# A change to a kernel

A Trainium2 kernel in raw Bass. Each change is traced through the code before it is run; then its result is given, and at the end why.

## The inputs

From the reference program:

~~~python
kernel_name = 'mk_gnn_preln_d4_gnn_r16_4f8170'
~~~

The reference program's inputs, by name, type and shape:

~~~text
x: float32 [625, 512]
src: int32 [20000]
dst: int32 [20000]
edge_attr_4: float32 [20000, 4]
edge_attr_64: float32 [20000, 64]
edge_attr_8: float32 [20000, 8]
edge_type_8: int32 [20000]
edge_weight: float32 [20000]
L0_gnn_W: float32 [512, 1024]
L0_gnn_b: float32 [512]
L1_gnn_basis0: float32 [4, 512, 512]
L1_gnn_comp0: float32 [8, 4]
L1_gnn_bias0: float32 [512]
L1_gnn_loop0: float32 [512, 512]
L1_gnn_basis1: float32 [4, 512, 512]
L1_gnn_comp1: float32 [8, 4]
L1_gnn_bias1: float32 [512]
L1_gnn_loop1: float32 [512, 512]
L2_gnn_W_up0: float32 [128, 128]
L2_gnn_W_up1: float32 [128, 128]
L2_gnn_W_mlp1: float32 [8, 64]
L2_gnn_W_mlp2: float32 [64, 64]
L2_gnn_W_mlp3: float32 [64, 64]
L2_gnn_W_mlp4: float32 [64, 512]
L2_gnn_W_out0: float32 [256, 128]
L2_gnn_W_out1: float32 [256, 128]
L3_gnn_W1: float32 [1088, 512]
L3_gnn_b1: float32 [512]
L3_gnn_W2: float32 [512, 512]
L3_gnn_b2: float32 [512]
L3_gnn_W3: float32 [1024, 512]
L3_gnn_b3: float32 [512]
L3_gnn_W4: float32 [512, 512]
L3_gnn_b4: float32 [512]
L3_gnn_gamma: float32 [512]
L3_gnn_beta: float32 [512]
~~~

## The kernel

This version passes the check below. Parts that the changes do not touch are left out, as marked.

~~~python
import numpy as np
import concourse.bass as bass
from concourse import mybir
from contextlib import ExitStack
FP32 = mybir.dt.float32
BF16 = mybir.dt.bfloat16
FP16 = mybir.dt.float16
I32 = mybir.dt.int32
U32 = mybir.dt.uint32
ALU = mybir.AluOpType
ACT = mybir.ActivationFunctionType
AX = mybir.AxisListType
P = 128
NODES, D, EDGES = 625, 512, 20000
NB, BN = 5, 125
EP = 125
EC = EDGES // EP
# ... lines 18 to 22 left out
NT = NG * TG
RECORD = 80
A64, A8, SMALL, SRC, DST = 0, 64, 72, 77, 78
Y, WEIGHT = 0, 4
RELS, BASES = 8, 4
MUL, HID = 128, 64
CELL = 16
BUCKETS = NB * (P // CELL)
PAIR = 2 * P
NI = (EDGES + NB * (PAIR - 1)) // PAIR + NB * (P // CELL - 1)
NI += (2 - NI) % 4
# ... lines 34 to 40 stand in the diff
NAMED = 0x3F80
SILU_2MOM = 1.679177
EPS = 1e-5
LIMIT = 20.0
# ... lines 45 to 47 left out
class Program:
    def __init__(self, nc, args, out):
        self.nc, self.inp, self.out = nc, args, out
        self.keep = ExitStack()
    def sb(self, name, shape, dt=FP32, ctx=None):
        return (ctx or self.keep).enter_context(self.nc.sbuf_tensor(name, shape, dt))
def constants(pg):
    nc = pg.nc
    pg.iota_free = pg.sb("iota_free", [P, P])
    pg.iota_src = pg.sb("iota_src", [P, PW], FP16)
    pg.iota_lane = pg.sb("iota_lane", [P, PT], BF16)
    pg.iota16 = pg.sb("iota16", [P, P], BF16)
    pg.lane_no = pg.sb("lane_no", [P, 1])
    pg.ident = pg.sb("ident", [P, P])
    pg.ones = pg.sb("ones", [P, P])
    pg.ident16 = pg.sb("ident16", [P, P], BF16)
    pg.before = pg.sb("before", [P, P])
    pg.ones16 = pg.sb("ones16", [P, 1], BF16)
    pg.ln2 = pg.sb("ln2", [P, 1])
    pg.log_bias = pg.sb("log_bias", [P, 1])
    pg.share_bias = pg.sb("share_bias", [P, 1])
    pg.record = pg.sb("slot_record", [P, NT, 4])
    pg.src_row = pg.sb("src_row", [P, NT], U32)
    pg.dst_in_block = pg.sb("dst_in_block", [P, NT])
    pg.block_of_tile = pg.sb("block_of_tile", [P, NT])
    pg.block_of_group = pg.sb("block_of_group", [1, NG], I32)
    pg.slot_row = pg.sb("slot_row", [EP, EC], U32)
    pg.x = pg.sb("x", [BN, NB, D])
    pg.x_stats = pg.sb("x_stats", [BN, NB, 6])
    pg.h_room = pg.sb("h", [P, NB, D])
    pg.h = pg.h_room[0:BN, :, :]
    pg.hT = pg.sb("hT", [P, D // P, NODES])
    pg.iota_twice = pg.hT[:, :, :].rearrange("p f n -> p (f n)")[:, PT:2 * PT].bitcast(BF16)\
        .rearrange("p (t j) -> p t j", j=2)
    pg.sorted = nc.dram_tensor("sorted_records", [NT * P, RECORD], FP32).ap()
    pg.pair_keep, pg.pair_once = ExitStack(), ExitStack()
    pg.pairs = pg.sb("pairs", [P, NB, COEFS + 1, PW], ctx=pg.pair_keep)
    pg.edge_record = pg.sb("edge_record", [P, LANDED, RECORD], ctx=pg.pair_keep)
    pg.last_ends = pg.sb("last_ends", [EP, EARLY - FIRST, 2], ctx=pg.pair_keep)
    pg.pair_src = pg.sb("pair_src", [P, PT], ctx=pg.pair_once)
    pg.pair_cell = pg.sb("pair_cell", [P, PT, CELL], BF16, pg.pair_once)
    pg.pair_high = pg.sb("pair_high", [P, PT, COEFS + 1], BF16, pg.pair_once)
    pg.pair_rest = pg.sb("pair_rest", [P, PT, COEFS], FP16, pg.pair_once)
    pg.pair_lane = pg.sb("pair_lane", [EP, EC], BF16, pg.pair_once)
    pg.pair_tile = pg.sb("pair_tile", [EP, EC], BF16, pg.pair_once)
    pg.key_part = pg.sb("key_part", [EP, 2, EC], FP16, pg.pair_once)
    pg.weight_part = pg.sb("weight_part", [EP, 3, EC], ctx=pg.pair_once)
    pg.weight_16 = pg.sb("edge_weight_16", [EP, 2, EC], BF16, pg.pair_once)
    pg.late_ends = pg.sb("late_ends", [EP, FIRST, 2], ctx=pg.pair_once)
    pg.column_of_item = pg.sb("column_of_item", [1, NI], I32, pg.pair_once)
    room = pg.pairs[:, :, :, :].rearrange("p s n d -> p (s n d)")
    late, rank, empty = (EC - EARLY) * RECORD, EC * BUCKETS, NT * RECORD // 5
    pg.late_record = room[0:EP, 0:late].rearrange("p (j r) -> p j r", r=RECORD)
    pg.bucket_rank = room[0:EP, late:late + rank].rearrange("p (b j) -> p b j", j=EC)
    pg.blank = room[:, late + rank:late + rank + empty]
    halves = room[0:EP, late + rank + empty:late + rank + empty + rank].bitcast(BF16)
    pg.first_in_row = halves[:, 0:rank].rearrange("p (b j) -> p b j", j=EC)
    pg.bucket_mine = halves[:, rank:2 * rank].rearrange("p (b j) -> p b j", j=EC)
    used = late + rank + empty + rank
    pg.bucket_slot = room[0:EP, used:used + rank].rearrange("p (b j) -> p b j", b=BUCKETS)
    pg.emptied = pg.keep.enter_context(nc.semaphore("emptied"))
# ... lines 109 to 114 stand in the diff
        @block.gpsimd
        def _(pool):
            nc.gpsimd.iota(pg.iota_free[:, :], [[1, P]], base=0, channel_multiplier=0,
# ... lines 118 to 131 left out
            nc.gpsimd.memset(pg.ones[:, :], 1.0).then_inc(filled, 1)
# ... lines 133 to 137 left out
            nc.gpsimd.affine_select(out=pg.before[:, :], in_=pg.ones[:, :], compare_op=ALU.is_gt, fill=0.0,
                                    base=0, pattern=[[1, P]], channel_multiplier=-1)
def place_edges(pg):
    nc = pg.nc
    with ExitStack() as ctx:
        edge_values = pg.h_room[0:EP, :, :].rearrange("p b d -> p (b d)")[:, 0:14 * EC].rearrange("p (n j) -> p n j", j=EC)
        src, rel, dst, block_of, in_block, sub, low, weight, key1, slot, unit = (edge_values[:, n, :] for n in range(11))
        in_block_i, sub_i, low_i = (edge_values[:, n, :].bitcast(I32) for n in range(11, 14))
        ints = pg.sb("ints", [EP, 3, EC], I32, ctx)
        bucket = pg.sb("bucket", [EP, EC], BF16, ctx)
        bucket_no = pg.sb("bucket_no", [P, BUCKETS], BF16, ctx)
        keep, mine = pg.first_in_row, pg.bucket_mine
        rank, late, blank = pg.bucket_rank, pg.late_record, pg.blank
        weight_16 = pg.weight_16
        key_part_i = pg.sb("key_part_i", [EP, 3, EC], I32, ctx)
# ... lines 153 to 178 left out
        sem = {n: ctx.enter_context(nc.semaphore(n)) for n in
# ... lines 180 to 182 left out
        records = pg.inp["edge_floats"].rearrange("(p j) r -> p j r", j=EC)
        def over_buckets(x, buckets):
            return x.rearrange("p (a j) -> p a j", a=1).broadcast_to([EP, buckets, EC])
        def over_j(x):
            return x.rearrange("p (b a) -> p b a", a=1).broadcast_to([EP, x.shape[1], EC])
        @block.sync
        def _(sp):
            sp.dma_start(ints[:, 1, :], pg.inp["dst"].rearrange("(p j) -> p j", j=EC)).then_inc(sem["dst_in"], 16)
            for n, name in ((0, "src"), (2, "edge_type_8")):
                sp.dma_start(ints[:, n, :], pg.inp[name].rearrange("(p j) -> p j", j=EC)).then_inc(sem["ints_in"], 16)
            sp.dma_start(pg.edge_record[0:EP, 0:EARLY, :], records[:, 0:EARLY, :]).then_inc(sem["record_in"], 16)
            sp.dma_start(late[:, :, :], records[:, EARLY:EC, :]).then_inc(sem["record_in"], 16)
# ... lines 195 to 199 left out
            sp.dma_start(pg.x[:, :, :], pg.inp["x"].rearrange("(b p) d -> p b d", p=BN)).then_inc(pg.x_in, 16)
            sp.wait_ge(sem["ints_in"], 32)
        @block.gpsimd
        def _(pool):
# ... lines 204 to 219 left out
            nc.gpsimd.tensor_copy(pg.block_of_tile[:, :].rearrange("p (g k) -> p g k", k=TG),
                                  group_blk[:, :].rearrange("p (g a) -> p g a", a=1).broadcast_to([P, NG, TG]))
# ... lines 222 to 227 left out
        def _(act):
            def fill(to, value):
                parts, size = to.shape
                return nc.scalar.activation(to, pg.ones[0:parts, 0:1].broadcast_to([parts, size]), ACT.Copy,
                                            scale=float(value))
            fill(keep[:, :, :].rearrange("p b j -> p (b j)"), 1.0).then_inc(sem["kept"], 1)
            act.wait_ge(sem["kept"], 1)
            fill(keep[:, :, 0], 0.0).then_inc(sem["kept"], 1)
# ... lines 236 to 240 left out
            nc.scalar.copy(weight[:, 0:EARLY], pg.edge_record[0:EP, 0:EARLY, SMALL + WEIGHT])
            nc.scalar.copy(weight[:, EARLY:EC], late[:, :, SMALL + WEIGHT]).then_inc(sem["weight_read"], 1)
# ... lines 243 to 250 left out
            for ends, at in ((pg.edge_record[0:EP, 0:EARLY, SRC:SRC + 2], slice(0, EARLY)),
                             (pg.late_ends, slice(EARLY, EARLY + FIRST)), (pg.last_ends, slice(EARLY + FIRST, EC))):
                nc.scalar.copy(ends[:, :, 0], ints[:, 0, at])
                nc.scalar.activation(ends[:, :, 1], ints[:, 1, at], ACT.Identity, bias=pg.ones[0:EP, 0:1])
        @block.tensor
        def _(pe):
            pe.wait_ge(sem["rows_counted"], 1)
            nc.tensor.matmul(row_ps[0:EP, 0:BUCKETS], pg.before[0:EP, 0:EP], in_row[:, :], start=True, stop=True)
            nc.tensor.matmul(row_ps[:, 64:64 + BUCKETS], pg.ones[0:EP, :], in_row[:, :],
# ... lines 260 to 264 left out
        def _(dve):
# ... lines 266 to 289 left out
            link(nc.vector.tensor_tensor_scan(out=rank[:, :, :].rearrange("p b j -> p (b j)"),
                                              data0=keep[:, :, :].rearrange("p b j -> p (b j)"),
                                              data1=mine[:, :, :].rearrange("p b j -> p (b j)"),
                                              initial=0.0, op0=ALU.mult, op1=ALU.add))
            nc.vector.tensor_copy(in_row[:, :], rank[:, :, EC - 1]).then_inc(sem["rows_counted"], 1)
# ... lines 295 to 314 left out
            nc.vector.tensor_tensor(group_past[:, :, :],
                                    group_no[:, :].rearrange("p (a g) -> p a g", a=1).broadcast_to([P, NB - 1, NG]),
                                    last_group[:, 0:NB - 1].rearrange("p (b a) -> p b a", a=1)
                                    .broadcast_to([P, NB - 1, NG]), ALU.is_ge).then_inc(sem["group_compared"], 1)
# ... lines 319 to 322 left out
            link(nc.vector.tensor_tensor(start[:, :].rearrange("p (b s) -> p b s", s=8),
                                         begin[:, :].rearrange("p (b s) -> p b s", s=8),
                                         block_base[:, :].rearrange("p (b a) -> p b a", a=1)
                                         .broadcast_to([P, NB, 8]), ALU.add))
# ... lines 327 to 369 left out
def order_pairs(pg):
    nc = pg.nc
    names_ps = pg.pair_once.enter_context(nc.psum_tensor("pair_names_ps", [P, 512], FP32))
    pg.names = names_ps[:, :].bitcast(BF16)[:, 0:PW]
    x_mv = pg.sb("x_mv", [BN, NB, 2], ctx=pg.pair_once)
    x_sd = pg.sb("x_sd", [BN, NB], ctx=pg.pair_once)
    pg.x_rs = pg.sb("x_rs", [BN, NB], ctx=pg.pair_once)
    pg.x_nmr = pg.sb("x_nmr", [BN, NB], ctx=pg.pair_once)
    with ExitStack() as ctx:
        TWOS = BATCH // 2
        lane_hot = pg.sb("pair_lane_hot", [EP, 2, TWOS, P, 2], BF16, ctx)
        BATCHES, WAITED = EC // BATCH, 4
        CLEARED = (EC - EARLY) * RECORD + EC * BUCKETS
        pairs = pg.pairs[:, :, :, :].rearrange("p s n d -> p (s n d)")
        HOTS = pairs.shape[1] - (3 * P + PT) * BATCH
        weight_hot = pairs[0:EP, HOTS:HOTS + 2 * P * BATCH].bitcast(BF16)\
            .rearrange("p (s c q l j) -> p s c q l j", s=2, c=2, q=TWOS, l=P)
        rest_hot = pairs[0:EP, HOTS + 2 * P * BATCH:HOTS + 3 * P * BATCH].bitcast(BF16)\
            .rearrange("p (s j l) -> p s j l", s=2, j=BATCH)
        tile_hot = pairs[0:EP, HOTS + 3 * P * BATCH:].bitcast(BF16)\
# ... lines 390 to 401 left out
        pg.minus_src = room_T[:, PT * COEFS:PT * (COEFS + 1)]
# ... lines 403 to 412 left out
        lanes_hot, keys_hot, weights_hot, rests_hot, free, zeroed, placed, comp_in, chain = (
            ctx.enter_context(nc.semaphore(n)) for n in (
                "pair_lanes_hot", "pair_keys_hot", "pair_weights_hot", "pair_rests_hot", "pair_hot_free", "pair_zeroed", "pair_placed",
                "pair_comp_in", "pair_chain"))
        names_made, masks_made, terms_made, terms_read, coefs_made, high_early, high_late = (
            ctx.enter_context(nc.semaphore(f"pair_{n}")) for n in (
# ... lines 419 to 423 left out
        x_chain, x_var, x_root = (ctx.enter_context(nc.semaphore(f"x_{n}")) for n in ("chain", "var", "root"))
        block = ctx.enter_context(nc.Block())
        @block.sync
        def _(sp):
# ... lines 428 to 431 left out
            sp.wait_ge(pg.x_in, 16)
        @block.gpsimd
        def _(pool):
            nc.gpsimd.memset(zero[:, :], 0.0).then_inc(zeroed, 1)
# ... lines 436 to 443 stand in the diff
            pe.wait_ge(zeroed, 1)
            def column(n):
                return slots_ps[:, n // 2, (n % 2) * PT:(n % 2 + 1) * PT]
# ... lines 447 to 467 left out
            last.then_inc(placed, 1)
# ... lines 469 to 471 left out
            for n in range(RELS):
                for m in range(2):
                    pe.wait_ge(terms_made, 2 * n + m + 1)
                    nc.tensor.matmul(coef_ps[:, m, 0:2 * PT], pg.ident[:, :],
                                     terms[:, m, :, :].rearrange("p n t -> p (n t)"),
# ... lines 477 to 482 stand in the diff
                act.wait_ge(free, i + 1)
                for j in range(BATCH):
                    last = nc.scalar.activation(rest_hot[:, i % 2, j, :], lane_hot[:, i % 2, j // 2, :, j % 2], ACT.Copy,
                                                scale=pg.weight_part[:, 2, bass.ds(BATCH * i + j, 1)])
                last.then_inc(rests_hot, 1)
# ... lines 488 to 495 stand in the diff
                for m in range(2):
                    if k >= 1:
                        act.wait_ge(terms_read, 2 * k + m - 1)
                    for n in range(2):
                        at = r * BASES + 2 * m + n
                        last = nc.scalar.activation(terms[:, m, n, :], masks[:, r, :], ACT.Copy, scale=comp[:, 1, at:at + 1])
# ... lines 502 to 505 left out
            act.wait_ge(x_var, 1)
            nc.scalar.sqrt(x_sd[:, :], x_sd[:, :]).then_inc(x_root, 1)
# ... lines 508 to 513 left out
        def _(dve):
# ... lines 515 to 519 left out
            def over(x, size):
                return x.rearrange("p (q a j) -> p q a j", a=1, j=2).broadcast_to([EP, TWOS, size, 2])
            def numbers(size):
                return pg.iota_twice[0:EP, 0:size, :].rearrange("p (a l) j -> p a l j", a=1)\
                    .broadcast_to([EP, TWOS, size, 2])
# ... lines 525 to 541 left out
            link(nc.vector.tensor_copy(lane_i[:, :], pg.lane_no[:, :]))
            for sb in range(NB):
                last = nc.vector.tensor_scalar(named_i[:, sb:sb + 1], lane_i[:, :], NAMED + sb * BN, None, ALU.add)
            link(last)
# ... lines 546 to 551 stand in the diff
            link(nc.vector.scalar_tensor_tensor(out=key[:, :], in0=slots_ps[:, 0, 0:PT], scalar=1024.0,
                                                in1=key[:, :], op0=ALU.mult, op1=ALU.add))
            nc.vector.tensor_tensor(weight[:, :], weight[:, :], slots_ps[:, 1, PT:2 * PT], ALU.add)
            link(nc.vector.tensor_scalar(key_i[:, :], key[:, :], -1.0, 0.0, ALU.add, ALU.max))
# ... lines 556 to 580 left out
            nc.vector.tensor_tensor(pg.pair_cell[:, :, :],
                                    low[:, :].rearrange("p (t a) -> p t a", a=1).broadcast_to([P, PT, CELL]),
                                    pg.iota16[:, 0:CELL].rearrange("p (a d) -> p a d", a=1)
                                    .broadcast_to([P, PT, CELL]), ALU.is_equal)
            dve.wait_ge(masks_made, RELS)
            for m in range(2):
                for k, r in enumerate(RELS_IN_ORDER[1:]):
                    for n in range(2 * m, 2 * m + 2):
                        c = comp[:, 0, r * BASES + n:r * BASES + n + 1]
                        last = nc.vector.scalar_tensor_tensor(out=coef[:, n, :], in0=masks[:, r, :], scalar=c,
                                                              in1=coef[:, n, :], op0=ALU.mult, op1=ALU.add)
                    if k == RELS - 2:
# ... lines 593 to 609 stand in the diff
            nc.vector.scalar_tensor_tensor(out=pg.x_nmr[:, :], in0=x_mv[:, :, 0], scalar=-1.0, in1=pg.x_rs[:, :],
                                           op0=ALU.mult, op1=ALU.mult)
            for n, (made, m) in enumerate(((high_early, 0), (high_late, 0), (high_late, 1), (high_early, 1))):
# ... lines 613 to 615 left out
                nc.vector.tensor_tensor(pg.pair_rest[:, :, at], early_coefs(m) if early else later_coefs(m),
                                        pg.pair_high[:, :, at], ALU.subtract)
def scatter_records(pg, columns):
# ... lines 619 to 625 stand in the diff
        .then_inc(pg.record_in, 16)
def name_ends(pg, begin, ends):
    for n, column in enumerate((SRC, DST)):
        last = pg.nc.scalar.copy(pg.edge_record[0:EP, begin:begin + ends.shape[1], column], ends[:, :, n])
    return last
def build_pairs(pg):
    nc = pg.nc
    ROUND, DVE_TURN = 4, 3
    with ExitStack() as ctx:
# ... lines 635 to 640 left out
        first_hot, off_made, second_hot, cells_made, used, added = (
            ctx.enter_context(nc.semaphore(f"pairs_{n}"))
# ... lines 643 to 645 left out
        def _(sp):
            sp.wait_ge(pg.scattered, 16 * FIRST)
            late_records(pg, sp, 0, FIRST)
# ... lines 649 to 674 left out
        def _(pool):
            with pool.Fori(0, NI // 2) as i:
                for h in range(2):
# ... lines 678 to 681 left out
                    for to, of in ((high, pg.pair_high), (rest, pg.pair_rest)):
                        n = of.shape[2]
                        last = nc.gpsimd.tensor_tensor(to[:, h, :, :, :], cells.broadcast_to([P, 2, n, CELL]),
                                                       of[:, bass.ds(t, 2), :].rearrange("p t (n a) -> p t n a", a=1)
                                                       .broadcast_to([P, 2, n, CELL]), ALU.mult)
                    last.then_inc(cells_made, 1)
        @block.scalar
        def _(act):
            act.sem_inc(second_hot, 1)
            def operand(g, h, second):
# ... lines 692 to 696 left out
                nc.scalar.activation(src_hot[:, h, 1, :], src_off[:, :], ACT.Relu, bias=pg.ones[:, 0:1],
                                     scale=-1.0).then_inc(second_hot, 1)
# ... lines 699 to 705 left out
            for b in range(NB):
                nc.scalar.activation(pg.h[:, b, :], pg.x[:, b, :], ACT.Relu, bias=pg.x_nmr[:, b:b + 1],
                                     scale=pg.x_rs[:, b:b + 1])
        @block.vector
        def _(dve):
# ... lines 711 to 716 left out
            def add(g, h):
# ... lines 718 to 721 left out
                into = pg.pairs[:, :, :, bass.ds(at, CELL)]
# ... lines 723 to 734 left out
def gather_sems(pg, ctx, tag, ring=2):
    nc = pg.nc
    sems = {n: ctx.enter_context(nc.semaphore(f"{tag}_{n}")) for n in ("idx_copied", "gather_free", "passed")}
    sems["arrived"] = pg.arrived
    sems["before"] = list(pg.landed)
# ... lines 740 to 742 left out
def normalize(pg, tag, columns=None, sp_work=None, pool_work=None, pe_work=None, halves=False, room=None, stats=None):
    nc = pg.nc
    with ExitStack() as ctx:
# ... lines 746 to 753 left out
        chain, var, root, scaled, normed, turned, high_made, taken = (
            ctx.enter_context(nc.semaphore(f"{tag}_{n}"))
# ... lines 756 to 758 left out
        def _(dve):
            if given:
                dve.sem_inc(chain, 1)
            else:
                for b in range(NB):
                    last = nc.vector.bn_stats(out=stats[:, b, :], in_=pg.x[:, b, :])
                last.then_inc(chain, 1)
            dve.wait_ge(chain, 1)
            for b in range(NB):
                last = nc.vector.bn_aggr(out=mv[:, b, :], in_=stats[:, b, :])
            last.then_inc(chain, 1)
            dve.wait_ge(chain, 2)
            nc.vector.tensor_scalar(sd[:, :], mv[:, :, 1], EPS, None, ALU.add).then_inc(var, 1)
# ... lines 772 to 788 left out
        def _(act):
# ... lines 790 to 794 left out
            for b in range(NB):
                nc.scalar.activation(pg.h[:, b, :], pg.x[:, b, :], ACT.Relu, bias=nmr[:, b:b + 1],
                                     scale=rs[:, b:b + 1]).then_inc(normed, 1)
# ... lines 798 to 824 left out
def row_on_all(row, partitions):
    return row.rearrange("(a n) -> a n", a=1).broadcast_to([partitions, row.shape[0]])
def weight_rows(w):
    return w.rearrange("(f p) n -> p f n", p=P)
def accumulate(nc, out, pairs):
    for n, (lhsT, rhs) in enumerate(pairs):
        last = nc.tensor.matmul(out, lhsT, rhs, start=(n == 0), stop=(n == len(pairs) - 1))
# ... lines 832 to 834 left out
def pair_columns(pg, sb, n, b):
    return pg.pairs[0:BN, sb, n, b * P:(b + 1) * P]
CONVS = 2
UT = 2 * TG
class ConvLoad:
    def __init__(self, pg, ctx):
        self.full = pg.sb("conv_w", [P, 4, D], ctx=ctx)
        self.w_in, self.w_split = (ctx.enter_context(pg.nc.semaphore(f"conv_{n}")) for n in ("w_in", "w_split"))
class ConvRoom:
    def __init__(self, pg, ctx, load):
# ... lines 845 to 847 left out
        self.spare = pg.pairs[:, :, COEFS, :]
        self.mixed = self.spare[:, :, 0:D].bitcast(BF16).rearrange("p n (a d) -> p n a d", a=2)
        self.bias = pg.sb("conv_bias", [BN, CONVS, D], ctx=ctx)
        self.w_high, self.w_read, self.bias_in = (
            ctx.enter_context(nc.semaphore(f"conv_{n}")) for n in ("w_high", "w_read", "bias_in"))
# ... lines 853 to 869 left out
def pair_high(pg, n):
    return pg.pairs[0:BN, :, n, :].bitcast(BF16)[..., 1::2]
def pair_low(pg, n):
    return pg.pairs[0:BN, :, n, :].bitcast(BF16)[..., 0::2]
def split_pairs(pg, n):
    return pg.nc.vector.tensor_tensor(pair_low(pg, n), pg.pairs[0:BN, :, n, :], pair_high(pg, n), ALU.subtract)
def hT_parts(pg):
    return pg.hT[:, :, :].rearrange("p f n -> p (f n)").bitcast(BF16).rearrange("p (a f n) -> p a f n", a=2, f=4)
def layer0(pg, conv, stats):
    nc = pg.nc
    with ExitStack() as ctx:
# ... lines 881 to 887 left out
        bias_in, counted, made, scaled, turned, high, low, out_made, added, biased, split, chain = (
            ctx.enter_context(nc.semaphore(f"first_{n}")) for n in (
                "bias_in", "counted", "made", "scaled", "turned", "high", "low", "out_made", "added", "biased",
                "split", "chain"))
        w_in, counts_early, counts_late, h_low, high_turned, h_turned, h_high, h_taken = (
            ctx.enter_context(nc.semaphore(f"first_{n}")) for n in (
                "w_in", "counts_early", "counts_late", "h_low", "high_turned", "h_turned", "h_high", "h_taken"))
        w_rest_in = ctx.enter_context(nc.semaphore("first_w_rest_in"))
# ... lines 896 to 990 left out
                nc.scalar.copy(totalT[:, 0, :, :], turn_ps[b % 2][:, :, 0:BN]).then_inc(high, 1)
        @block.gpsimd
        def _(pool):
# ... lines 994 to 1004 stand in the diff
            def link(ins):
                done[0] += 1
                ins.then_inc(chain, 1)
# ... lines 1008 to 1012 left out
            def scale(b):
# ... lines 1014 to 1022 left out
            def add(b):
# ... lines 1024 to 1027 left out
                nc.vector.bn_stats(out=stats[:, b, :], in_=pg.x[:, b, :])
# ... lines 1029 to 1032 left out
            nc.vector.tensor_tensor(linked[1][:, at, :], pg.pairs[0:BN, at, COEFS, :], linked[0][:, at, :],
# ... lines 1034 to 1039 left out
            scale(0)
# ... lines 1041 to 1043 left out
            for b in range(NB):
                total_low(b)
                if b + 1 < NB:
                    scale(b + 1)
# ... lines 1048 to 1052 left out
def relation_conv(pg, c, room, stats):
# ... lines 1054 to 1060 left out
    with ExitStack() as ctx:
# ... lines 1062 to 1064 left out
        ends_named = ctx.enter_context(nc.semaphore(f"rc{c}_ends_named"))
        mix_made, mix_high, mix_taken, mix_read, out_made, chain, h_made, turned_h, h_high, h_taken = (
            ctx.enter_context(nc.semaphore(f"rc{c}_{n}")) for n in
            ("mix_made", "mix_high", "mix_taken", "mix_read", "out_made", "chain", "h_made", "turned_h", "h_high",
             "h_taken"))
        if c == 1:
            pg.attr_parts = nc.dram_tensor("attr_parts", [NG, P, SG], BF16).ap()
            pg.attr8T = nc.dram_tensor("attr8T", [NT, SMALL - A8, P], FP32).ap()
            landing = pg.edge_record
# ... lines 1074 to 1076 left out
            size = NT * (SMALL - A8)
            small = h_room[:, 0:size].rearrange("p (s t a) -> p s t a", s=SETS, t=16)
            halves = h_room[:, size:size + UT * P].bitcast(BF16)
# ... lines 1080 to 1084 left out
            high_made, low_made, turned_made, turned_taken, stored, chunk_read, small_made, small_taken, small_stored = (
                ctx.enter_context(nc.semaphore(f"attr_{n}")) for n in (
                    "high_made", "low_made", "turned_made", "turned_taken", "stored", "chunk_read", "small_made", "small_taken",
                    "small_stored"))
            landed = [ctx.enter_context(nc.semaphore(f"attr_landed{n}")) for n in range(2)]
# ... lines 1090 to 1098 left out
        def _(sp):
            def land(n):
                rows = pg.sorted.rearrange("(t p) r -> p t r", p=P)
                if n >= 2:
                    sp.wait_ge(chunk_read, n - 1)
                at = n % 2 * CU * UT
# ... lines 1105 to 1117 stand in the diff
                for u in range(UNITS):
                    sp.wait_ge(turned_taken, u + 1)
                    sp.dma_start(pg.attr_parts[2 * u:2 * u + 2, :, :].rearrange("g r e -> r g e"),
# ... lines 1121 to 1128 left out
                                 small_turned[:, n, 0:sets.stop - sets.start, :]).then_inc(small_stored, 16)
                sp.wait_ge(stored, 16 * UNITS)
                sp.wait_ge(small_stored, 16 * len(rounds()))
# ... lines 1132 to 1137 stand in the diff
                scatter_records(pg, range(EARLY + FIRST, EC))
        @block.tensor
        def _(pe):
# ... lines 1141 to 1209 left out
        def _(act):
# ... lines 1211 to 1216 left out
            for n in range(STEPS):
# ... lines 1218 to 1226 left out
                if c == 0 and n == NB:
                    act.wait_ge(pg.record_in, 32)
                    name_ends(pg, FIRST, pg.last_ends).then_inc(ends_named, 1)
# ... lines 1230 to 1244 left out
        def _(dve):
# ... lines 1246 to 1294 left out
            def finish(b):
# ... lines 1296 to 1299 left out
                else:
                    link(nc.vector.tensor_tensor(pg.x[:, b, :], pg.x[:, b, :], out_ps[b][0:BN, :], ALU.add))
                    link(nc.vector.tensor_tensor(pg.x[:, b, :], pg.x[:, b, :], bias, ALU.add))
                    nc.vector.bn_stats(out=stats[:, b, :], in_=pg.x[:, b, :])
# ... lines 1304 to 1314 left out
def layers_0_and_1(pg):
    with ExitStack() as ctx:
        conv = ConvLoad(pg, ctx)
        layer0(pg, conv, pg.x_stats)
        room = ConvRoom(pg, ctx, conv)
        normalize(pg, "n1", halves=True, room=room, stats=pg.x_stats)
        for c in range(CONVS):
            relation_conv(pg, c, room, pg.x_stats)
# ... lines 1323 to 1334 left out
def message_pass(pg, tag, tableU, total, room, later):
# ... lines 1336 to 1339 left out
    with ExitStack() as ctx:
# ... lines 1341 to 1357 left out
        (parts_made, cleared, hot_ready, scattered, layer_made, layer_done, low_made,
         tp_ready, t12_ready, turned_made, q_made, msg_dve, msg_act, added) = (
            ctx.enter_context(nc.semaphore(f"u_{n}")) for n in (
                "parts_made", "cleared", "hot_ready", "scattered", "layer_made",
                "layer_done", "low_made", "tp_ready", "t12_ready", "turned_made", "q_made", "msg_dve", "msg_act", "added"))
        attr_in = [ctx.enter_context(nc.semaphore(f"u_attr_in{h}")) for h in range(2)]
# ... lines 1364 to 1367 left out
        def _(sp):
# ... lines 1369 to 1377 left out
            for i in range(FIRST_LOAD + len(loads)):
                for h in range(2):
                    attributes(2 * i + h, h)
                if i >= FIRST_LOAD:
                    for to, src in loads[i - FIRST_LOAD]:
                        sp.dma_start(to, src).then_inc(later.edge_in, 16)
# ... lines 1384 to 1387 left out
        def _(pool):
# ... lines 1389 to 1396 left out
            def gather(r, k):
                b = r * TG + k
                nc.gpsimd.indirect_dma_start(
                    out=got[:, b, :], out_offset=None, in_=tableU,
                    in_offset=bass.IndirectOffsetOnAxis(ap=idx[:, r, k:k + 1], axis=0)).then_inc(arrived[b], 16)
# ... lines 1402 to 1415 left out
        def _(pe):
# ... lines 1417 to 1432 left out
            def scatter(g, h, k):
# ... lines 1434 to 1441 left out
                nc.tensor.matmul(sum_ps[h][0:BN, D:M], hot[:, h * TG + k, :], msg[:, k, D:M],
                                 start=(k == 0), stop=(k == TG - 1)).then_inc(scattered, 1)
# ... lines 1444 to 1460 left out
        def _(act):
            def layer(g, h, n):
                act.wait_ge(layer_made, 3 * g + n + 1 + 6)
                scale = 1.0 / np.sqrt(8.0) if n == 0 else SILU_2MOM / np.sqrt(float(HID))
                to = (hid[0][:, :], hid[1][:, :], hid3[:, h, :])[n]
                nc.scalar.activation(to, mlp_ps[:, 0:HALF], ACT.Silu, scale=float(scale)).then_inc(layer_done, 1)
            def vector_paths(g, h, k):
                t = g * TG + k
                act.wait_ge(t12_ready, t + 1)
                for m, at in enumerate((0, 2, 3, 4)):
                    of = slice(MUL, 2 * MUL) if m else slice(0, MUL)
                    last = nc.scalar.activation(msg[:, k, at * MUL:(at + 1) * MUL], t12[:, k % 2, of], ACT.Copy,
                                                scale=pg.record[:, bass.ds(t, 1), Y + m])
# ... lines 1474 to 1483 left out
        def _(dve):
# ... lines 1485 to 1488 left out
            def hot_group(g, h):
                dve.wait_ge(scattered, g * TG + TG)
                nc.vector.tensor_tensor(
                    hot[:, h * TG:(h + 1) * TG, :],
                    pg.iota_free[:, 0:BN].rearrange("p (a n) -> p a n", a=1).broadcast_to([P, TG, BN]),
                    pg.dst_in_block[:, bass.ds(g * TG, TG)].rearrange("p (k a) -> p k a", a=1)
                    .broadcast_to([P, TG, BN]), ALU.is_equal).then_inc(hot_ready, 1)
            def turn(g, r, k):
                for b in (r * TG + k, r * TG + k + 1):
                    dve.wait_ge(sems["arrived"][b], sems["before"][b] + (g - r) * (16 // RING) + 16)
                nc.vector.tensor_tensor(
# ... lines 1500 to 1502 left out
                    .broadcast_to([P, 2, 3, MUL]), ALU.mult).then_inc(turned_made, 1)
# ... lines 1504 to 1511 left out
            def paths(g, r, k, more):
# ... lines 1513 to 1515 left out
                s0 = got[:, b, 0:MUL].rearrange("p (a u) -> p a u", a=1).broadcast_to([P, 2, MUL])
                dve.wait_ge(scattered, t + TG + 1)
# ... lines 1518 to 1524 left out
                nc.vector.scalar_tensor_tensor(
                    out=msg[:, k, 5 * MUL:8 * MUL].rearrange("p (m u) -> p m u", m=3),
                    in0=tp[:, 2 * MUL:3 * MUL].rearrange("p (a u) -> p a u", a=1).broadcast_to([P, 3, MUL]),
# ... lines 1528 to 1535 left out
            def add(g, h):
                at = nc.vector.value_load(pg.block_of_group[0:1, bass.ds(g, 1)], min_val=0, max_val=NB - 1)
                dve.wait_ge(scattered, (g + 1) * TG + 2 * TG)
# ... lines 1539 to 1558 left out
            dve.sem_inc(scattered, 2 * TG)
# ... lines 1560 to 1573 left out
def edge_mlp_pass(pg, table_src, by_dst, w_attr, w_attr_rest, w2, later, gathers, total):
# ... lines 1575 to 1580 left out
    with ExitStack() as ctx:
# ... lines 1582 to 1592 left out
        (hot_ready, scattered, hotT_ready, pre_ready, grown1, widened1, logged1, den1_ready,
         mish1_ready, low1, two_ready, two_biased, grown2, widened2, logged2, den2_ready, mish2_ready,
         low2, added) = (
            ctx.enter_context(nc.semaphore(f"e_{n}")) for n in (
                "hot_ready", "scattered", "hotT_ready", "pre_ready", "grown1", "widened1",
# ... lines 1598 to 1610 left out
        def _(sp):
# ... lines 1612 to 1617 left out
            for i in range(len(loads)):
# ... lines 1619 to 1621 left out
                for to, src in loads[i]:
                    sp.dma_start(to, src).then_inc(later.tail_in, 16)
# ... lines 1624 to 1655 left out
        def _(pe):
# ... lines 1657 to 1681 left out
            def second_layer(n, g, r, u, i):
# ... lines 1683 to 1686 left out
                pairs = []
                for f in range(4):
                    high, low = upper(first[:, r % 2, f, tile]), first_low[:, r % 2, f, tile]
                    pairs += [(high, w2[:, 0, f, :]), (high, w2[:, 1, f, :]), (low, w2[:, 0, f, :])]
                accumulate(nc, two_ps[:, i, :], pairs).then_inc(two_ready, 1)
            def scatter(n, g, r, u):
# ... lines 1693 to 1701 left out
                last.then_inc(scattered, 1)
# ... lines 1703 to 1716 left out
        def _(act):
# ... lines 1718 to 1721 left out
            def grow2(n, u):
                act.wait_ge(two_biased, 2 * n + 2 + 2)
                act.wait_ge(scattered, n - 1 + 2)
                nc.scalar.activation(act2[:, u, :, :], lin2[:, u, :, :], ACT.Exp).then_inc(grown2, 1)
            def log1(n, u):
                act.wait_ge(widened1, n + 1)
                nc.scalar.activation(act1[:, u, :, :], act1[:, u, :, :], ACT.Ln, scale=LOG_SCALE,
                                     bias=pg.log_bias[:, 0:1]).then_inc(logged1, 1)
            def log2(n, u):
                act.wait_ge(widened2, n + 1)
                nc.scalar.activation(act2[:, u, :, :], act2[:, u, :, :], ACT.Ln, scale=LOG_SCALE,
                                     bias=pg.log_bias[:, 0:1]).then_inc(logged2, 1)
            def share1(n, u):
                act.wait_ge(logged1, n + 1)
                nc.scalar.activation(act1[:, u, :, :], act1[:, u, :, :], ACT.Exp, scale=-1.0,
                                     bias=pg.share_bias[:, 0:1]).then_inc(den1_ready, 1)
            def share2(n, u):
                act.wait_ge(logged2, n + 1)
                nc.scalar.activation(act2[:, u, :, :], act2[:, u, :, :], ACT.Exp, scale=-1.0,
# ... lines 1741 to 1759 left out
        def _(dve):
# ... lines 1761 to 1765 left out
            def hot_rows(g, h):
                dve.wait_ge(scattered, 2 * g - 2 + 2)
                nc.vector.tensor_tensor(
                    hot[:, h * TG:(h + 1) * TG, :],
                    pg.iota16[:, :].rearrange("p (a n) -> p a n", a=1).broadcast_to([P, TG, P]),
                    pg.dst_in_block[:, bass.ds(g * TG, TG)].rearrange("p (k a) -> p k a", a=1)
                    .broadcast_to([P, TG, P]), ALU.is_equal).then_inc(hot_ready, 1)
# ... lines 1773 to 1796 left out
            def add(g, r):
                at = nc.vector.value_load(pg.block_of_group[0:1, bass.ds(g, 1)], min_val=0, max_val=NB - 1)
                dve.wait_ge(scattered, 2 * g + 2 + 2)
# ... lines 1800 to 1828 left out
            dve.sem_inc(scattered, 2)
# ... lines 1830 to 1843 left out
class MessageWeights:
    def __init__(self, pg, ctx):
# ... lines 1846 to 1850 left out
        self.zeroed, self.loaded, self.table_stored = (
            ctx.enter_context(nc.semaphore(f"u_{n}")) for n in ("zeroed", "loaded", "table_stored"))
    def clear(self, pg, pool):
        for to in (self.w1[:, :], self.w2[:, :], self.w3[:, :], self.w4[:, :, :]):
            pg.nc.gpsimd.memset(to, 0.0).then_inc(self.zeroed, 1)
    def load(self, pg, sp):
        sp.wait_ge(self.zeroed, 4)
        for to, src in ((self.w1, "W_mlp1"), (self.w2, "W_mlp2"), (self.w3, "W_mlp3")):
            rows = pg.inp[f"L2_gnn_{src}"].shape[0]
            for n in range(2):
                sp.dma_start(to[n * rows:(n + 1) * rows, n * HID:(n + 1) * HID],
# ... lines 1862 to 1864 left out
class LaterWeights:
    def __init__(self, pg, ctx):
# ... lines 1867 to 1873 left out
        self.edge_in, self.tail_in, self.table_stored = (
            ctx.enter_context(nc.semaphore(f"later_{n}")) for n in ("edge_in", "tail_in", "table_stored"))
# ... lines 1876 to 1893 left out
def up_rows(pg, room, table):
    nc = pg.nc
    with ExitStack() as ctx:
# ... lines 1897 to 1899 left out
        w_in, made, taken = (ctx.enter_context(nc.semaphore(f"up_{n}")) for n in ("w_in", "made", "taken"))
# ... lines 1901 to 1908 left out
        normalize(pg, "n2", stats=pg.x_stats, columns=irreps, sp_work=load, pool_work=lambda pool: room.clear(pg, pool))
# ... lines 1910 to 1931 left out
def out_rows(pg, later, total):
    nc = pg.nc
    scale = SILU_2MOM / np.sqrt(float(HID)) / np.sqrt(float(MUL)) / np.sqrt(2.0 * MUL) / 10.0
    with ExitStack() as ctx:
# ... lines 1936 to 1940 left out
        turned, first_taken, second_taken, made, read, chain = (
            ctx.enter_context(nc.semaphore(f"out_{n}"))
# ... lines 1943 to 1977 left out
        def _(dve):
# ... lines 1979 to 1989 left out
            for b in range(NB):
# ... lines 1991 to 1995 left out
                nc.vector.scalar_tensor_tensor(out=xv, in0=ps[:, MUL:D].rearrange("p (m u) -> p m u", m=3),
                                               scalar=float(scale), in1=xv, op0=ALU.mult, op1=ALU.add)
                link(nc.vector.scalar_tensor_tensor(out=pg.x[:, b, 0:MUL], in0=ps[:, 0:MUL], scalar=float(scale),
                                                    in1=pg.x[:, b, 0:MUL], op0=ALU.mult, op1=ALU.add))
                nc.vector.scalar_tensor_tensor(out=pg.x[:, b, 0:MUL], in0=inner_ps[b % 2][0:BN, 0:MUL],
                                               scalar=float(scale / np.sqrt(3.0)), in1=pg.x[:, b, 0:MUL],
                                               op0=ALU.mult, op1=ALU.add).then_inc(read, 1)
                dve.wait_ge(read, b + 1)
                nc.vector.bn_stats(out=pg.x_stats[:, b, :], in_=pg.x[:, b, :])
# ... lines 2005 to 2014 left out
class EdgeGathers:
    def __init__(self, pg, ctx):
# ... lines 2017 to 2022 left out
        self.attr_in = [ctx.enter_context(pg.nc.semaphore(f"e_attr_in{h}")) for h in range(2)]
# ... lines 2024 to 2026 left out
    def destinations(self, pg, sp, g, h):
        sp.dma_start(self.dst_all[:, h, :], pg.dst_row[bass.ds(g, 1), :].broadcast_to([BN, SG]))\
# ... lines 2029 to 2035 left out
    def gather(self, pg, table, r, k):
        pg.nc.gpsimd.indirect_dma_start(
            out=self.got[:, r * TG + k, :], out_offset=None, in_=table,
            in_offset=bass.IndirectOffsetOnAxis(ap=self.idx[:, r, k:k + 1], axis=0))\
            .then_inc(self.sems["arrived"][r * TG + k], 16)
def edge_tables(pg, later, table, by_dst, w_attr, w_attr_rest, w2, gathers, total):
    nc = pg.nc
    pg.dst_row = nc.dram_tensor("dst_row", [NG, SG], BF16).ap()
    with ExitStack() as ctx:
# ... lines 2045 to 2050 left out
        dst_made, dst_taken, src_made, src_high, src_taken, to_made, to_taken, to_high, w_high, stored, table_stored, cleared = (
            ctx.enter_context(nc.semaphore(f"tables_{n}"))
# ... lines 2053 to 2122 left out
        def _(sp):
            sp.wait_ge(dst_taken, 1)
            to = pg.dst_row.rearrange("g (k p) -> (g k) p", p=P)
            for n, (t0, size) in enumerate(spans):
                sp.dma_start(to[t0:t0 + size, :], dst_turned[0:size, n, :]).then_inc(stored, 16)
# ... lines 2128 to 2138 left out
def node_tail(pg, later, total):
    nc = pg.nc
    with ExitStack() as ctx:
# ... lines 2142 to 2154 left out
        (turned, taken, made, clamped, grown, mish_chain, shared, mished, u_turned, u_taken, out_made, summed,
         h_ready, x_ready, var, root, scaled, normed, chain, final, stored) = (
            ctx.enter_context(nc.semaphore(f"tail_{n}")) for n in (
# ... lines 2158 to 2212 left out
        def _(act):
# ... lines 2214 to 2218 left out
            def mish(b):
# ... lines 2220 to 2222 left out
                nc.scalar.activation(e[:, b, :], e[:, b, :], ACT.Square, bias=pg.ones[0:BN, 0:1]).then_inc(mish_chain, 1)
                act.wait_ge(mish_chain, 3 * b + 2)
                nc.scalar.activation(e[:, b, :], e[:, b, :], ACT.Ln, bias=pg.ones[0:BN, 0:1]).then_inc(mish_chain, 1)
# ... lines 2226 to 2234 left out
            for n, blocks in enumerate(batches):
# ... lines 2236 to 2238 left out
                for b in blocks:
                    nc.scalar.activation(e[:, b, :], e[:, b, :], ACT.Identity, bias=nmr[:, b:b + 1],
                                         scale=rs[:, b:b + 1]).then_inc(normed, 1)
        @block.vector
        def _(dve):
# ... lines 2244 to 2268 left out
            def variance(blocks):
                at = slice(blocks.start, blocks.stop)
                nc.vector.tensor_scalar(sd[:, at], mv[:, at, 1], EPS, None, ALU.add).then_inc(var, 1)
# ... lines 2272 to 2326 left out
    pg = Program(nc, args, out)
# ... lines 2328 to 2349 left out
~~~

## The check

Each version is built for the chip and then run in the instruction-level simulator with its race detector on. The run must end, and the outputs must be finite and agree with the reference within bounds. A version can fail by a data race, a semaphore race, a deadlock, NaN or inf, wrong values, a read of memory that it has not written, or a refusal by the build. The simulator fills memory that was never written with NaN and refuses most reads of bytes that still belong to an earlier tile.

## Change 1, to the kernel above

~~~diff
--- before.py
+++ after.py
@@ -34,7 +34,8 @@
 PT = 2 * NI
 EARLY = EC // 2
 LANDED = EC // 2
-FIRST = 64
+FIRST = 52
+BESIDE = 64
 BATCH = 8
 PW = NB * P
 COEFS = 2 * BASES
@@ -109,6 +110,7 @@
     pg.x_in = pg.keep.enter_context(nc.semaphore("x_in"))
     pg.record_in = pg.keep.enter_context(nc.semaphore("late_record_in"))
     pg.scattered = pg.keep.enter_context(nc.semaphore("record_scattered"))
+    pg.late_scattered = pg.keep.enter_context(nc.semaphore("late_record_scattered"))
     pg.arrived = [pg.keep.enter_context(nc.semaphore(f"arrived{b}")) for b in range(RING * TG)]
     pg.landed = [0] * (RING * TG)
     with nc.semaphore("filled") as filled, nc.Block() as block:
@@ -436,8 +438,6 @@
             nc.gpsimd.memset(pairs[:, 0:CLEARED], 0.0)
             pool.wait_ge(pg.emptied, 16 * 5)
             scatter_records(pg, range(0, FIRST))
-            pool.wait_ge(placed, 1)
-            nc.gpsimd.memset(pairs[:, HOTS:], 0.0)
         @block.tensor
         def _(pe):
             pe.sem_inc(free, 2)
@@ -477,6 +477,8 @@
                                      start=(n == 0), stop=(n == RELS - 1)).then_inc(terms_read, 1)
         @block.scalar
         def _(act):
+            def clear(to):
+                nc.scalar.activation(to, pg.ones[:, 0:1].broadcast_to(list(to.shape)), ACT.Copy, scale=0.0)
             size = (HOTS - CLEARED) // (BATCHES - WAITED)
             for i in range(BATCHES):
                 act.wait_ge(lanes_hot, i + 1)
@@ -488,8 +490,9 @@
                 if i >= WAITED:
                     act.wait_ge(pg.emptied, 16 * 5)
                     at = CLEARED + (i - WAITED) * size
-                    to = pairs[:, at:at + size]
-                    nc.scalar.activation(to, pg.ones[:, 0:1].broadcast_to(list(to.shape)), ACT.Copy, scale=0.0)
+                    clear(pairs[:, at:at + size])
+            act.wait_ge(placed, 1)
+            clear(pairs[:, HOTS:])
             act.wait_ge(comp_in, 32)
             for k, r in enumerate(RELS_IN_ORDER):
                 act.wait_ge(masks_made, k + 1)
@@ -546,6 +549,16 @@
             link(nc.vector.tensor_scalar(named_i[:, :], named_i[:, :], 16, None, ALU.arith_shift_left))
             nc.vector.tensor_copy(named[:, :, :], named_i[:, :].bitcast(FP32).rearrange("p (b a) -> p b a", a=1)
                                   .broadcast_to([P, NB, P])).then_inc(names_made, 1)
+            dve.wait_ge(pg.x_in, 16)
+            for b in range(NB):
+                last = nc.vector.bn_stats(out=pg.x_stats[:, b, :], in_=pg.x[:, b, :])
+            last.then_inc(x_chain, 1)
+            dve.wait_ge(x_chain, 1)
+            for b in range(NB):
+                last = nc.vector.bn_aggr(out=x_mv[:, b, :], in_=pg.x_stats[:, b, :])
+            last.then_inc(x_chain, 1)
+            dve.wait_ge(x_chain, 2)
+            nc.vector.tensor_scalar(x_sd[:, :], x_mv[:, :, 1], EPS, None, ALU.add).then_inc(x_var, 1)
             dve.wait_ge(placed, 1)
             nc.vector.tensor_copy(weight[:, :], slots_ps[:, 2, 0:PT])
             link(nc.vector.tensor_copy(key[:, :], slots_ps[:, 0, PT:2 * PT]))
@@ -593,17 +606,6 @@
                         last.then_inc(coefs_made, 1)
                     else:
                         link(last)
-                if m == 0:
-                    dve.wait_ge(pg.x_in, 16)
-                    for b in range(NB):
-                        last = nc.vector.bn_stats(out=pg.x_stats[:, b, :], in_=pg.x[:, b, :])
-                    last.then_inc(x_chain, 1)
-                    dve.wait_ge(x_chain, 1)
-                    for b in range(NB):
-                        last = nc.vector.bn_aggr(out=x_mv[:, b, :], in_=pg.x_stats[:, b, :])
-                    last.then_inc(x_chain, 1)
-                    dve.wait_ge(x_chain, 2)
-                    nc.vector.tensor_scalar(x_sd[:, :], x_mv[:, :, 1], EPS, None, ALU.add).then_inc(x_var, 1)
             dve.wait_ge(x_root, 1)
             nc.vector.reciprocal(pg.x_rs[:, :], x_sd[:, :]).then_inc(x_chain, 1)
             dve.wait_ge(x_chain, 3)
@@ -619,7 +621,8 @@
     for j in columns:
         pg.nc.gpsimd.indirect_dma_start(
             out=pg.sorted, out_offset=bass.IndirectOffsetOnAxis(ap=pg.slot_row[:, j:j + 1], axis=0),
-            in_=pg.edge_record[0:EP, j % EARLY, :], in_offset=None).then_inc(pg.scattered, 16)
+            in_=pg.edge_record[0:EP, j % EARLY, :], in_offset=None).then_inc(
+                pg.scattered if j < EARLY else pg.late_scattered, 16)
 def late_records(pg, sp, begin, end):
     sp.dma_start(pg.edge_record[0:EP, begin:end, :],
                  pg.inp["edge_floats"].rearrange("(p j) r -> p j r", j=EC)[:, EARLY + begin:EARLY + end, :])\
@@ -994,11 +997,10 @@
             at = slice(EARLY_SETS, NB)
             nc.gpsimd.tensor_tensor(linked[1][:, at, :], pg.pairs[0:BN, at, COEFS, :], linked[0][:, at, :],
                                     ALU.subtract).then_inc(counts_late, 1)
-            scatter_records(pg, range(FIRST, FIRST + 5))
             pool.wait_ge(bias_in, 16)
             for b in range(NB):
                 nc.gpsimd.tensor_tensor(pg.x[:, b, :], pg.x[:, b, :], bias[:, :], ALU.add).then_inc(biased, 1)
-            scatter_records(pg, range(FIRST + 5, EARLY))
+            scatter_records(pg, range(FIRST, BESIDE))
         @block.vector
         def _(dve):
             done = [0]
@@ -1105,13 +1107,14 @@
                 sp.dma_start(landing[:, at:at + chunk(n).stop - chunk(n).start, :], rows[:, chunk(n), :])\
                     .then_inc(landed[n % 2], 16)
             if c == 0:
-                sp.wait_ge(pg.scattered, 16 * EARLY)
-                late_records(pg, sp, FIRST, EARLY)
                 for m in range(1, BASES + 2):
                     load_conv_weight(pg, room, sp, m)
+                    if m == 2:
+                        sp.wait_ge(pg.scattered, 16 * EARLY)
+                        late_records(pg, sp, FIRST, EARLY)
             else:
                 load_conv_weight(pg, room, sp, FIRST_WEIGHT + 1)
-                sp.wait_ge(pg.scattered, 16 * EC)
+                sp.wait_ge(pg.late_scattered, 16 * (EC - EARLY))
                 land(0)
                 land(1)
                 load_conv_weight(pg, room, sp, FIRST_WEIGHT + 2)
@@ -1132,6 +1135,7 @@
         @block.gpsimd
         def _(pool):
             if c == 0:
+                scatter_records(pg, range(BESIDE, EARLY))
                 pool.wait_ge(pg.record_in, 16)
                 scatter_records(pg, range(EARLY, EARLY + FIRST))
                 pool.wait_ge(ends_named, 1)
~~~

### Trace

1. The hunks, in the diff's order.
 - Constants: `FIRST` 64 to 52, new `BESIDE = 64`. Shapes touched: `late_ends`, `last_ends`.
 - `constants`: new semaphore `pg.late_scattered`.
 - `order_pairs` gpsimd: loses `pool.wait_ge(placed, 1)` and the memset of `pairs[:, HOTS:]`.
 - `order_pairs` scalar: helper `clear`; after the batch loop, wait on `placed` and clear `pairs[:, HOTS:]`.
 - `order_pairs` vector: the `bn_stats`/`bn_aggr`/`x_sd` block moves from after the m == 0 sums to before `dve.wait_ge(placed, 1)`.
 - `scatter_records`: increments `pg.scattered` for j < 80, else `pg.late_scattered`.
 - `layer0` gpsimd: scatters only 52..63, after the bias adds.
 - `relation_conv` sync: for c == 0 the wait and second `late_records` follow the load of m == 2; for c == 1 the wait is on `late_scattered`.
 - `relation_conv` gpsimd, c == 0: scatters 64..79 first.

2. Numbers. EC = 20000/125 = 160, EARLY = LANDED = 80. The pair count is (20000 + 5·255)//256 = 83, plus 5·7 = 35, so 118; (2 − 118) % 4 = 0, so NI = 118 and PT = 236. `pairs` flattens to 5·9·640 = 28800 columns. HOTS = 28800 − (384 + 236)·8 = 23840. CLEARED = 80·80 + 160·40 = 12800.

3. `FIRST` shapes. `late_ends` becomes [125, 52, 2] and `last_ends` [125, 28, 2]. The filling loop uses `slice(EARLY, EARLY + FIRST)` = 80..131 (52 columns) and `slice(EARLY + FIRST, EC)` = 132..159 (28 columns), so both match. `last_ends` grows by 12·2·4 = 96 bytes and `late_ends` shrinks by the same. While both are held the sum is unchanged; after `pair_once` closes, 96 bytes more stay. The total cannot be formed from the printed lines, and the growth is small.

4. Coverage of scatters. 0..51 in `order_pairs`, 52..63 in `layer0`, 64..79 at the head of the c = 0 conv, 80..131 after `record_in` 16, 132..159 after `ends_named`. All 160 columns occur once. Early total 80·16 = 1280 on `scattered`; late total also 1280 on `late_scattered`.

5. Does the wait in `build_pairs`, `sp.wait_ge(pg.scattered, 16 * FIRST)` = 832, count only the right increments? At that point exactly 52 scatters have been issued; the next ones are in `layer0`, a later block. The full 832 therefore means all 52 have landed, which agrees with the Trainium skill's DMA page: only the full count of 16 per DMA says the data has landed. `late_records(pg, sp, 0, FIRST)` then overwrites rows 0..51, which no unfinished scatter reads.

6. Rows 52..79. Scatters 52..63 and 64..79 read rows 52..79 with the early records, whose SRC and DST were written for all of `0:EARLY` in `place_edges`. Nothing overwrites them until `late_records(pg, sp, FIRST, EARLY)`, behind `sp.wait_ge(pg.scattered, 16 * EARLY)`.

7. Could that 1280 wait be met by late scatters? The pool only needs `record_in` 16, which comes from the first late load, so 80..131 may be in flight while sync still waits. On one shared semaphore those increments could fill the count while an early scatter was unfinished. The line `pg.scattered if j < EARLY else pg.late_scattered` separates them: `scattered` can reach 1280 only when all 80 early DMAs are complete.

8. Late scatters 80..131 read rows 0..51 while the second late load writes rows 52..79: disjoint. Scatters 132..159 read rows 52..79 after `ends_named`, which follows `act.wait_ge(pg.record_in, 32)` and `name_ends(pg, FIRST, pg.last_ends)` over 28 rows. The naming of rows 0..51 from `late_ends` in `build_pairs` is left out.

9. c == 1: `sp.wait_ge(pg.late_scattered, 16 * (EC - EARLY))` = 1280 covers the late half. The early half was awaited on the same sync queue during c == 0. So `land(0)` reads `sorted` complete and may overwrite `edge_record`. No printed line still waits for 16·EC on `scattered`.

10. Can the new place of the second load deadlock? In c == 0, act stops at n == NB = 5 for `record_in` 32. Sync reaches that load only after `load_conv_weight` for m = 1 and 2. Pool needs nothing from sync to issue 64..79. The remaining dependence is whatever the m = 2 load waits for: `full` is a single landing [P, 4, D], so it plausibly waits for weight 1 to be split. If weight 1 is prepared before step 5, sync gets through; if act prepares it after its own wait, there is a cycle. `load_conv_weight` and act's lines 1218 to 1226 are left out, so this stays an unproved risk. The loads m ≥ 3 have no effect on `record_in`.

11. Moved clear. `clear(pairs[:, HOTS:])` is [128, 4960], fp32, Copy with scale 0 from the filled `ones`: finite times zero, and the same form as the existing clears. The range holds `weight_hot`, `rest_hot` and `tile_hot`. `act.wait_ge(placed, 1)` stands on `last.then_inc(placed, 1)`, the final placing matmul; the TensorE page says matmuls start and complete in order, so all reads by PE are over, and the writes PE had awaited too.

12. Does act waiting on `placed` stall PE? The rest operands PE needs were all signalled by `rests_hot` in the 20 batches before it, so no cycle. The middle range is 23840 − 12800 = 11040 = 16·690, fully cleared by batches 4..19; 0..12799 is still cleared by pool. Nothing printed touches the tail again until `build_pairs`, a later block. Removing pool's wait leaves only scatters after `emptied`, which do not touch `pairs`.

13. Moved statistics. `dve.wait_ge(pg.x_in, 16)` goes with the block, so `pg.x` is loaded. `x_chain` still goes 1, 2, then 3 at the reciprocal; `x_var` 1 feeds act's sqrt, and `x_root` returns. The buffers `x_stats`, `x_mv`, `x_sd` have their own allocations, and `x` is not rewritten before `layer0`.

14. Which orderings did the old place supply? Between m = 0 and m = 1 it drained Vector through `x_chain`. The m = 1 sums touch `coef` columns 2 and 3, whose earlier writes precede the m = 0 `link`s. The last m = 0 sum is read through `coefs_made` by the makers of the high halves, and the first pair_rest entry is tagged `high_early`; its wait, in lines 613 to 615, is left out. No printed read depended on the removed waits.

15. `layer0`: the bias adds still follow `pool.wait_ge(bias_in, 16)`, and moving scatters behind them only delays DMAs. Across the following block the count reaches 64·16 = 1024, with no wait on it there. One extra semaphore is used; the semaphore total cannot be summed from the print.

16. Weighing. The riskiest new access is the second late load over rows 52..79 beside early scatters; the split semaphore with the 1280 wait closes it. The clear on act is closed by `placed`. The open point is the hidden wait of the m = 2 weight load against act's stop at step 5, which would be a hang. No printed line shows a fault, so the forecast is a pass.

Verdict before the run: it passes the check (chance of passing: 85 in 100).

### Result

The version passed the check. It also gave the right result on a Trainium2 chip.

## Why change 1 passed

A near version failed with a semaphore race:

~~~text
SemaphoreRace: SP (I-3183) waits for semaphore $103 record_scattered >= 1280, which can be met by Pool (I-3198) (incremented it to 1040), Pool (I-3201) (incremented it to 1056), Pool (I-3204) (incremented it to 1072), Pool (I-3207) (incremented it to 1088), Pool (I-3210) (incremented it to 1104), Pool (I-3213) (incremented it to 1120), Pool (I-3216) (incremented it to 1136), Pool (I-3219) (incremented it to 1152), Pool (I-3222) (incremented it to 1168), Pool (I-3225) (incremented it to 1184), Pool (I-3228) (incremented it to 1200), Pool (I-3231) (incremented it to 1216), Pool (I-3234) (incremented it to 1232), Pool (I-3237) (incremented it to 1248), Pool (I-3240) (incremented it to 1264), Po [cut]
~~~

From that version to this one:

~~~diff
--- before.py
+++ after.py
@@ -111,4 +111,5 @@
     pg.record_in = pg.keep.enter_context(nc.semaphore("late_record_in"))
     pg.scattered = pg.keep.enter_context(nc.semaphore("record_scattered"))
+    pg.late_scattered = pg.keep.enter_context(nc.semaphore("late_record_scattered"))
     pg.arrived = [pg.keep.enter_context(nc.semaphore(f"arrived{b}")) for b in range(RING * TG)]
     pg.landed = [0] * (RING * TG)
@@ -621,5 +622,6 @@
         pg.nc.gpsimd.indirect_dma_start(
             out=pg.sorted, out_offset=bass.IndirectOffsetOnAxis(ap=pg.slot_row[:, j:j + 1], axis=0),
-            in_=pg.edge_record[0:EP, j % EARLY, :], in_offset=None).then_inc(pg.scattered, 16)
+            in_=pg.edge_record[0:EP, j % EARLY, :], in_offset=None).then_inc(
+                pg.scattered if j < EARLY else pg.late_scattered, 16)
 def late_records(pg, sp, begin, end):
     sp.dma_start(pg.edge_record[0:EP, begin:end, :],
@@ -1106,11 +1108,12 @@
                     .then_inc(landed[n % 2], 16)
             if c == 0:
-                sp.wait_ge(pg.scattered, 16 * EARLY)
-                late_records(pg, sp, FIRST, EARLY)
                 for m in range(1, BASES + 2):
                     load_conv_weight(pg, room, sp, m)
+                    if m == 2:
+                        sp.wait_ge(pg.scattered, 16 * EARLY)
+                        late_records(pg, sp, FIRST, EARLY)
             else:
                 load_conv_weight(pg, room, sp, FIRST_WEIGHT + 1)
-                sp.wait_ge(pg.scattered, 16 * EC)
+                sp.wait_ge(pg.late_scattered, 16 * (EC - EARLY))
                 land(0)
                 land(1)
~~~

The easiest place to break was `sp.wait_ge(pg.scattered, 16 * EARLY)`, which guards the overwrite of record rows 52 to 79 by `late_records(pg, sp, FIRST, EARLY)`. Scatters 64 to 79 are now issued by Pool in the same block as that wait, and scatters 80 to 131 follow once `record_in` reaches 16.

The line that keeps it right is `pg.scattered if j < EARLY else pg.late_scattered`. Only 80 DMAs increment `scattered`, so 80·16 = 1280 needs all of them, and the late wait counts its own 1280.

The near version put all 160 scatters on `scattered`. Its message says the wait for 1280 "can be met by" several Pool increments. The printed ones, 1040 to 1264, fit the scatters from j = 64 on; the list is cut, so that late scatters are among them is likely. The rule from the two runs is that different sets of increments must not be able to meet one wait. The Trainium skill's DMA page gives the hardware side: DMAs sharing a semaphore can fill a count before an earlier one has landed. On the chip the near version is not run.

The original kernel also shared `scattered`, but issued the first 64 early scatters in `order_pairs` and the last 16 in `layer0`, in blocks before the one with the wait. Those earlier blocks likely protected it. The move of the wait past the m == 2 load does not itself remove the shared count.

The trace in hindsight. The forecast was right. Step 7 decided it: it asked whether late increments could fill the early count and closed this with the split semaphore, which is what the near version lacked.

Recounted: NI 118, PT 236, HOTS 23840, CLEARED 12800, 16·690 = 11040, counts 832, 1024, 1280 and 1280, 28 rows in `last_ends`.

Step 10 rested on a guess about the hidden `load_conv_weight` waits; the pass in simulator and on chip shows no hang in those runs. Step 14's early writes to `coef` and the waits before `pair_rest`, step 8's naming of rows 0 to 51, and the space and semaphore totals in steps 3 and 15 rested on left-out lines; the build and check raised nothing there.

To carry over. When a change moves DMA issues into the block where another queue waits on their shared count, list every increment that can be in flight at that wait, and check that each one the wait does not count is ordered after the wait or after the increments that it counts.
